# A change to a kernel

A Trainium2 kernel in raw Bass. Each change is traced through the code before it is run; then its result is given, and at the end why.

## The inputs

The reference program's inputs, by name, type and shape:

~~~text
x: float32 [1250, 768]
src: int32 [20000]
dst: int32 [20000]
edge_type_3: int32 [20000]
node_type_3: int32 [1250]
L0_gnn_norm_g: float32 [768]
L0_gnn_norm_b: float32 [768]
L0_gnn_W1: float32 [768, 768]
L0_gnn_a_src1: float32 [4, 192]
L0_gnn_a_dst1: float32 [4, 192]
L0_gnn_b1: float32 [768]
L0_gnn_W2: float32 [768, 192]
L0_gnn_a_src2: float32 [2, 96]
L0_gnn_a_dst2: float32 [2, 96]
L0_gnn_b2: float32 [192]
L0_gnn_Wu: float32 [960, 768]
L0_gnn_bu: float32 [768]
L1_gnn_W1: float32 [768, 768]
L1_gnn_b1: float32 [768]
L1_gnn_W2: float32 [768, 768]
L1_gnn_b2: float32 [768]
L2_gnn_W1: float32 [768, 1024]
L2_gnn_a_src1: float32 [4, 256]
L2_gnn_a_dst1: float32 [4, 256]
L2_gnn_b1: float32 [1024]
L2_gnn_g1: float32 [1024]
L2_gnn_be1: float32 [1024]
L2_gnn_Wr1: float32 [768, 1024]
L2_gnn_br1: float32 [1024]
L2_gnn_W2: float32 [1024, 768]
L2_gnn_a_src2: float32 [1, 768]
L2_gnn_a_dst2: float32 [1, 768]
L2_gnn_b2: float32 [768]
L2_gnn_g2: float32 [768]
L2_gnn_be2: float32 [768]
L2_gnn_Wr2: float32 [1024, 768]
L2_gnn_br2: float32 [768]
L3_gnn_node_emb: float32 [3, 128]
L3_gnn_w_rel1: float32 [3, 896, 896]
L3_gnn_w_root1: float32 [896, 896]
L3_gnn_b1: float32 [896]
L3_gnn_w_rel2: float32 [3, 896, 768]
L3_gnn_w_root2: float32 [896, 768]
L3_gnn_b2: float32 [768]
L3_gnn_w_rel3: float32 [3, 768, 768]
L3_gnn_w_root3: float32 [768, 768]
L3_gnn_b3: float32 [768]
~~~

## The kernel

This version passes the check below. Parts that the changes do not touch are left out, as marked.

~~~python
import collections
from contextlib import ExitStack
import numpy as np
import concourse.bass as bass
import concourse.mybir as mybir
F32 = mybir.dt.float32
F32R = mybir.dt.float32r
F16 = mybir.dt.float16
BF16 = mybir.dt.bfloat16
I32 = mybir.dt.int32
U16 = mybir.dt.uint16
ALU = mybir.AluOpType
ACT = mybir.ActivationFunctionType
AX = mybir.AxisListType.X
RMAX = bass.bass_isa.ReduceOp.max
P = 125
NT = 10
N = P * NT
D = 768
# ... lines 20 to 22 left out
REL = 3
# ... lines 24 to 29 left out
NEG = -1.0e30
# ... lines 31 to 34 left out
PITCH = P + 1
# ... lines 36 to 48 left out
class Kernel:
    N_CONSTS = 11
    def __init__(self, nc, ctx):
        def sb(name, shape, dt):
            return ctx.enter_context(nc.sbuf_tensor(name, shape, dt))
        self.psum = ctx.enter_context(nc.psum_tensor("psum", [128, 8, BANK], F32))
        self.ident = sb("ident", [128, 128], F32)
# ... lines 56 to 61 left out
        self.low_row = sb("low_row", [128, 1], F32)
        self.low_three = sb("low_three", [128, 1], F32)
# ... lines 64 to 70 stand in the diff
            return ctx.enter_context(nc.sbuf_tensor(name, shape, dt))
        def sem(name):
            return signals.new(name)
# ... lines 74 to 101 left out
        turned = sem("cm_turned")
# ... lines 103 to 108 left out
        ps = k.psum
        with nc.Block(no_gpsimd_drain=True) as block:
            @block.sync
# ... lines 112 to 117 stand in the diff
                    for r in range(REL):
                        sp.dma_start(k.c_dram[r][:, :, cols], k.counts[:, :, r, cols]).then_inc(k.c_out, 16)
# ... lines 120 to 134 left out
            def _(dve):
                n = [0]
                def step(ins):
                    n[0] += 1
                    ins.then_inc(chain, 1)
                    dve.wait_ge(chain, n[0])
# ... lines 141 to 159 left out
                dve.wait_ge(turned, 1)
# ... lines 161 to 234 left out
            def _(act):
                act.sem_inc(acc_free, 2)
                def copy_tile(n, v):
# ... lines 238 to 244 left out
                    act.copy(k.degrees[:, :, bass.ds(n * J, J)], sums).then_inc(acc_free, 1)
# ... lines 246 to 250 left out
def constants(nc, k):
    with nc.Block(no_gpsimd_drain=True) as block:
        @block.gpsimd
        def _(pool):
            pool.memset(k.ident[:], 0.0).then_inc(k.consts, 1)
# ... lines 256 to 263 left out
            pool.tensor_copy(k.ident16[:], k.ident[:]).then_inc(k.consts, 1)
# ... lines 265 to 272 left out
def finish_counts(nc, k):
    with ExitStack() as ctx:
        signals = ctx.enter_context(Signals(nc))
        def sb(name, shape, dt):
            return ctx.enter_context(nc.sbuf_tensor(name, shape, dt))
# ... lines 278 to 284 stand in the diff
        degree = sb("degree", [P, REL + 1, NT], F32)
        some = sb("some", [P, REL, NT], F32)
        summed = sem("fc_summed")
        link_ready = sem("fc_link_ready")
# ... lines 289 to 291 left out
        turned = sem("fc_turned")
        mask_out = sem("fc_mask_out")
        ps = k.psum
        ps16 = k.psum[:].bitcast(BF16)
        flat = k.ctot[:].rearrange("p b n -> p (b n)")
        diag = flat[:, :(NT - 1) * (N + P)].rearrange("p (b w) -> p b w", b=NT - 1)[:, :, :P]
        last_diag = flat[:, (NT - 1) * (N + P):]
        with nc.Block(no_gpsimd_drain=True) as block:
            @block.sync
            def _(sp):
                for r in range(REL):
                    sp.dma_start(k.c_dram[r][:, :, 4 * N // 5:], k.counts[:, :, r, 4 * N // 5:]).then_inc(k.c_out, 16)
# ... lines 304 to 312 left out
            def _(dve):
                steps = [0]
                def step(ins):
# ... lines 316 to 326 stand in the diff
                dve.tensor_tensor(k.inv[:, 0:REL], degree[:, 0:REL], some[:], ALU.mult)
                step(dve.tensor_scalar(degree[:, REL], deg[:, 0], 1.0, None, ALU.add))
                step(dve.tensor_tensor(degree[:, REL], degree[:, REL], deg[:, 1], ALU.add))
                step(dve.tensor_tensor(degree[:, REL], degree[:, REL], deg[:, 2], ALU.add))
                step(dve.tensor_reduce(widest[:], degree[:, REL], AX, ALU.max))
                dve.wait_ge(maxed, 1)
# ... lines 333 to 358 stand in the diff
            def _(pe):
                for i in range(NT):
                    for h in range(2):
                        n = 2 * i + h
                        pe.wait_ge(link_ready, NT)
                        if n >= 2:
                            pe.wait_ge(mask_out, n - 1)
# ... lines 366 to 368 left out
                        ins.then_inc(turned, 1)
def turn_rows(nc, k, tag, width, rows, ht, ln=False, relu=False, gain=None, extra=(), x_out=None, relu2=None,
              emb=None, ht2=None, gain2=None, size=128, low=None, table=None, bias=None):
    two_rounds = bool(relu2) or ht2 is not None
    wide = width + (emb[0].shape[1] if emb else 0)
    kb = (wide + size - 1) // size
    halves = (kb + 3) // 4
    with ExitStack() as ctx:
        signals = ctx.enter_context(Signals(nc))
        def sb(name, shape, dt):
            return ctx.enter_context(nc.sbuf_tensor(f"{tag}_{name}", shape, dt))
        def sem(name):
            return signals.new(f"{tag}_{name}")
        in_place = rows.shape[0] == P
        rs = rows if in_place else sb("rows", [P, NT, width], F32)
        behind = sb("behind", [P, NT, wide - width], F32) if emb else None
        add = sb("add", [P, 2, width], F32) if extra else None
        gb = sb("gb", [P, 2, width], F32) if gain or gain2 else None
        def piece(t, q):
# ... lines 388 to 390 left out
            if in_place and len(rows.shape) == 4:
                ch = rows.shape[3] // size * size
# ... lines 393 to 403 left out
        rstd = sb("rstd", [P, NT], F32)
# ... lines 405 to 407 left out
        gained = sem("gained")
# ... lines 409 to 414 left out
        turned = sem("turned")
# ... lines 416 to 431 left out
            table = sb("table", [P, emb[0].shape[0], emb[0].shape[1]], F32)
            emb_in = sem("emb_in")
        tables = EmbTables(nc, k, ctx, signals, *table) if table else None
        with nc.Block(no_gpsimd_drain=True) as block:
# ... lines 436 to 583 left out
            def _(act):
                roots = [0]
                def root_of(t):
                    roots[0] += 1
                    act.wait_ge(var_ready, roots[0])
                    act.activation(rstd[:, t:t + 1], mv[:, t, 1:2], ACT.Sqrt, bias=k.eps[0:P, 0:1]).then_inc(root, 1)
                def take(out, n, t):
                    for h in range(halves):
                        act.wait_ge(turned, n * halves + h + 1)
# ... lines 593 to 615 left out
            def _(pe):
                n = 0
                for t in range(NT + 2):
                    if tables and 1 <= t < 5:
                        tables.multiply(pe, (2 * t - 2, 2 * t - 1))
                    for o, tile in turned_at(t):
                        pe.wait_ge(rows_ready, n + 1)
                        for h in range(halves):
# ... lines 624 to 627 left out
                            for b in range(4 * h, min(kb, 4 * h + 4)):
                                w = min(size, wide - size * b)
                                ins = pe.transpose(k.psum[0:w, 2 * (n % 2) + h, (b - 4 * h) * P:(b - 4 * h + 1) * P],
# ... lines 631 to 641 stand in the diff
    R = 3
    with ExitStack() as ctx:
        signals = ctx.enter_context(Signals(nc))
        def sb(name, shape, dt=F32):
# ... lines 646 to 655 stand in the diff
        mv = sb("mv", [P, 2, NT, 2])
        rstd = sb("rstd", [P, 2, NT])
        less = sb("less", [P, 2, NT])
# ... lines 659 to 667 stand in the diff
        var2 = sem("var2")
        root1 = sem("root1")
# ... lines 670 to 677 left out
        y_made = sem("y_made")
# ... lines 679 to 681 left out
        turned = sem("turned")
# ... lines 683 to 685 left out
        def row(t):
            return rs[:, t, :, :span] if padded else rs[:, t, :width]
# ... lines 688 to 703 left out
        with nc.Block(no_gpsimd_drain=True) as block:
            @block.sync
            def _(sp):
                if own:
# ... lines 708 to 714 stand in the diff
                    tables.load(sp)
                for i in range(NT + 2):
                    t = i - 2
                    if t >= 0 and x_out is not None:
                        sp.wait_ge(y_made, t + 1)
# ... lines 720 to 731 stand in the diff
                    tables.finish(sp)
            @block.gpsimd
            def _(pool):
                if kind == "gain":
                    for t in range(NT):
                        pool.wait_ge(r_in[t % 2], 16 * (t // 2 + 1))
                        pool.wait_ge(clipped, t + 1)
# ... lines 739 to 752 stand in the diff
                def mean1(t):
                    dve.wait_ge(stat1, t + 1)
                    dve.bn_aggr(mv[:, 0, t], st1[:, t].rearrange("p h s -> p (h s)")).then_inc(var1, 1)
                def inverse1(t):
                    dve.wait_ge(root1, t + 1)
                    dve.reciprocal(rstd[:, 0, t:t + 1], rstd[:, 0, t:t + 1]).then_inc(inv1, 1)
                def minus1(t):
# ... lines 760 to 767 stand in the diff
                def shift1(t):
# ... lines 769 to 776 stand in the diff
                                                 ALU.add).then_inc(shifted, 1)
                def stats2(t):
                    dve.wait_ge(y_made, t + 1)
# ... lines 780 to 785 left out
                def inverse2(t):
                    dve.wait_ge(root2, t + 1)
                    dve.reciprocal(rstd[:, 1, t:t + 1], rstd[:, 1, t:t + 1]).then_inc(inv2, 1)
                def minus2(t):
                    dve.wait_ge(inv2, t + 1)
# ... lines 791 to 797 stand in the diff
                    dve.scalar_tensor_tensor(ring[:, t % R], row(t), mv[:, 1, t, 0:1], gb[:, 0], ALU.subtract,
                                             ALU.mult).then_inc(scaled2, 1)
# ... lines 800 to 849 left out
            def _(act):
                n = 0
                def take(o, t):
                    for h in range(halves):
                        act.wait_ge(turned, n * halves + h + 1)
# ... lines 855 to 858 left out
                for i in range(last):
                    if i < NT:
                        act.wait_ge(var1, i + 1)
                        act.activation(rstd[:, 0, i:i + 1], mv[:, 0, i, 1:2], ACT.Sqrt, bias=k.eps[0:P, 0:1]).then_inc(root1, 1)
                    t = i - 1
                    if 0 <= t < NT and kind in ("plain", "both"):
                        act.wait_ge(less1, t + 1)
                        act.activation(row(t), row(t), ACT.Relu, bias=less[:, 0, t:t + 1],
                                       scale=rstd[:, 0, t:t + 1]).then_inc(y_made, 1)
# ... lines 868 to 912 left out
    def __init__(self, w, to, bias=None, count=None, pre=None, post=None, fin=None, out=None, x=None, v=None,
                 dots=(), at=None):
        self.dots, self.at = dots, at
        self.w, self.to, self.bias, self.count, self.pre, self.post = w, to, bias, count, pre, post
        self.fin, self.out, self.x, self.v = fin, out, x, v
class Rows:
    def __init__(self, nc, k, ctx, tag, heads, d_row=True):
        def sb(name, shape):
            return ctx.enter_context(nc.sbuf_tensor(f"{tag}_{name}", shape, F32))
        def sem(name):
            return ctx.enter_context(nc.semaphore(f"{tag}_{name}"))
        self.s_row = sb("s_row", [P, N])
        self.d_row = sb("d_row", [P, 2, 2, N]) if d_row else None
        self.wide = sb("wide", [P, heads, NT])
# ... lines 927 to 938 left out
def split_products(nc, k, tag, blocks, jobs, relations=False, scores=None, v_bias=None, rows=None):
    kb = len(blocks)
# ... lines 941 to 947 left out
    with ExitStack() as ctx:
        signals = ctx.enter_context(Signals(nc))
        def sb(name, shape, dt):
            return ctx.enter_context(nc.sbuf_tensor(f"{tag}_{name}", shape, dt))
        def sem(name):
            return signals.new(f"{tag}_{name}")
# ... lines 954 to 968 left out
            fin = sb("fin", [P, 2, cw], F32)
        bias = sb("bias", [P, cw], F32) if biased else None
# ... lines 971 to 1002 left out
        x_in = [sem(f"x_in{n}") for n in range(2)]
        stored = [sem(f"stored{n}") for n in range(2)]
        ps = k.psum
# ... lines 1006 to 1011 left out
        with nc.Block(no_gpsimd_drain=True) as block:
# ... lines 1013 to 1091 left out
                def split_w(j):
                    if j >= 2:
                        pool.wait_ge(mm_done, NT * (j - 1))
                    for b, (_, _, rows) in enumerate(blocks):
                        n = j * kb + b
                        raw = w_raw[0:rows, n % RAW, :width(j)]
                        pool.wait_ge(raw_in[n % RAW], 16 * (n // RAW + 1))
                        pool.tensor_copy(w_hi[0:rows, j % 2, b, :width(j)], raw).then_inc(hi_made, 1)
                        pool.wait_ge(hi_made, n - kb + 1)
                        pool.tensor_tensor(w_lo[0:rows, j % 2, b, :width(j)], raw,
                                           w_hi[0:rows, j % 2, b, :width(j)].bitcast(F32), ALU.subtract).then_inc(lo_made, 1)
# ... lines 1103 to 1113 left out
                def add_bias(j):
                    job = jobs[j]
                    if job.at is None:
                        return
                    before = sum(len(q.dots) for q in jobs[:j]) * 2 * NT
                    nh, cn = job.v.shape[2], job.v.shape[3]
                    row = shift_row[:, job.at:job.at + nh * cn].rearrange("p (h c) -> p h c", h=nh)
                    for t in range(NT):
                        pool.wait_ge(dotted, before + 2 * len(job.dots) * (t + 1))
                        pool.tensor_tensor(job.v[:, t], job.v[:, t], row, ALU.add).then_inc(shifted, 1)
# ... lines 1124 to 1303 left out
            def _(pe):
                ng = len(row_groups())
                large = flag(pe, k, tag) if aggs else None
                def bank_read(j, m):
                    if jobs[j].to != "acc":
                        pe.wait_ge(act_read, m + 1 - NT * sum(q.to == "acc" for q in jobs[:j]))
                    if jobs[j].to != "v":
                        pe.wait_ge(dve_read, m + 1 - NT * sum(q.to == "v" for q in jobs[:j]))
# ... lines 1312 to 1345 left out
                for j, job in enumerate(jobs):
# ... lines 1347 to 1358 left out
                    if job.to == "agg":
                        pe.wait_ge(dve_read, NT * sum(q.to != "v" for q in jobs[:j + 1]))
# ... lines 1361 to 1365 left out
                        with pe.Fori(1, NT // 2) as i:
                            for u in range(2):
# ... lines 1368 to 1374 stand in the diff
    NE, LOOK = slots, 2
    n_banks = 6 if fill else 8
    rows_at = [0, 1, 2]
    chunks = parts.shape[2] // heads
    places, used = [], 0
    for _, _, wide in passes:
# ... lines 1381 to 1399 left out
    def inverses(p):
        wide = passes[p][2]
# ... lines 1402 to 1412 left out
    ps = k.psum
    n_inverses = len(inverses(0))
    jobs, blocks, when = fill if fill else ((), (), {})
    kb, fw = len(blocks), max([j.w.shape[1] for j in jobs], default=0)
    RING, RAWS = kb + 2, 2
    n_tiles = NT * len(jobs)
# ... lines 1419 to 1423 left out
    with ExitStack() as ctx:
        signals = ctx.enter_context(Signals(nc))
        def sb(name, shape, dt):
            return ctx.enter_context(nc.sbuf_tensor(f"{tag}_{name}", shape, dt))
        def sem(name):
            return signals.new(f"{tag}_{name}")
# ... lines 1430 to 1438 left out
        if diag is None and not given:
            diag = sb("diag", [P, 2, NT, P], F32)
# ... lines 1441 to 1446 left out
        if jobs:
            f_bias = sb("f_bias", [P, sum(j.w.shape[1] for j in jobs)], F32)
            f_more = sb("f_more", [P, more.shape[0]], F32) if more is not None else None
            w_raw = sb("w_raw", [128, RAWS, fw], F32)
            w_hi = sb("w_hi", [128, RING, fw], F32R)
            w_lo = sb("w_lo", [128, RING, fw], F32R)
# ... lines 1453 to 1458 stand in the diff
        diag_made = sem("diag_made")
        row_done = sem("row_done")
# ... lines 1461 to 1476 left out
        f_bias_in = sem("f_bias_in")
# ... lines 1478 to 1480 left out
        w_used = sem("w_used")
        l_hi_made = sem("l_hi_made")
# ... lines 1483 to 1488 stand in the diff
            return passes[m // NT][0]
        with nc.Block(no_gpsimd_drain=True) as block:
            @block.sync
            def _(sp):
                def read_s(h):
                    sp.wait_ge(topped, topped_by(h - 1))
                    sp.dma_start(s_row[:], rows.s_dram[h].partition_broadcast(P)).then_inc(s_in, 16)
                def read_wide(h):
                    if h >= 2:
                        sp.wait_ge(scored, NT * (h - 1))
                    sp.dma_start(d_row[:, h % 2, 0], rows.wide_dram[h].partition_broadcast(P)).then_inc(wide_in[h % 2], 16)
# ... lines 1500 to 1503 left out
                def read_rest(h):
# ... lines 1505 to 1507 left out
                    sp.dma_start(d_row[:, h % 2, 1], rows.rest_dram[h].partition_broadcast(P)).then_inc(rest_in[h % 2], 16)
                def load_w(n):
                    j, b = divmod(n, kb)
                    if n >= RAWS:
# ... lines 1512 to 1517 stand in the diff
                    sp.dma_start(jobs[j].out.rearrange("(t p) f -> p t f", p=P)[:, t],
                                 fin[:, f % 2, :jobs[j].w.shape[1]]).then_inc(stored[f % 2], 16)
                left = max(1, given)
                if given:
                    sp.wait_ge(rows.cols_written, 32 * given)
                if given and not early:
                    sp.dma_start(d_row[:, 0, 0], rows.wide_dram[0].partition_broadcast(P)).then_inc(wide_in[0], 16)
                    sp.wait_ge(rows.rest_written, 16)
                    sp.dma_start(d_row[:, 0, 1], rows.rest_dram[0].partition_broadcast(P)).then_inc(rest_in[0], 16)
                for n in range(RAWS if jobs else 0):
                    load_w(n)
                if vec is not None:
                    sp.dma_start(vec[:], bias.partition_broadcast(P)).then_inc(vec_in, 16)
                at = 0
                for j in jobs:
                    sp.dma_start(f_bias[:, at:at + j.w.shape[1]], j.bias.partition_broadcast(P)).then_inc(f_bias_in, 16)
# ... lines 1534 to 1541 stand in the diff
                    sp.wait_ge(cols_made, 2)
                    for dst, src in ((rows.s_dram, s_col), (rows.wide_dram, d_wide)):
                        sp.dma_start(dst[left:].rearrange("h (t p) -> p h t", p=P), src[:, left:],
                                     allow_slow_non_contiguous=True).then_inc(written, 16)
                    sp.wait_ge(written, 32)
                if not given and heads > 1:
                    read_s(1)
                    read_wide(1)
# ... lines 1550 to 1555 stand in the diff
                        if j + 1 < len(jobs) and t == NT - 1:
                            for b in range(4, kb):
                                load_w(kb * (j + 1) + b)
                    h, b = divmod(s, NT)
# ... lines 1560 to 1570 left out
                for n in range(2 if jobs else 0):
                    sp.wait_ge(stored[n], 16 * ((n_tiles + 1 - n) // 2))
# ... lines 1573 to 1579 stand in the diff
                    if n >= RING:
                        j, b = divmod(n - RING, kb)
# ... lines 1582 to 1584 left out
                            pool.wait_ge(filled, NT * (j + 1))
                    pool.tensor_copy(w_hi[:, n % RING, :w], raw).then_inc(w_hi_made, 1)
# ... lines 1587 to 1592 stand in the diff
                def step(ins):
                    n[0] += 1
                    ins.then_inc(chain, 1)
                    dve.wait_ge(chain, n[0])
                def make_diag(col, m):
                    if m >= 2:
                        dve.wait_ge(row_done, 3 * (m - 1))
                    dve.tensor_tensor(diag[:, m % 2], k.ident[0:P, 0:P].unsqueeze(1).broadcast_to([P, NT, P]),
                                      col.unsqueeze(2).broadcast_to([P, NT, P]), ALU.mult).then_inc(diag_made, 1)
                tops = [0]
                def largest(h, t):
                    if given and h == 1:
                        dve.wait_ge(rows.s_in, 32)
                    elif h:
                        dve.wait_ge(s_in, 16 * (h - 1 if given else h))
# ... lines 1608 to 1664 left out
                def split_low(f):
# ... lines 1666 to 1671 left out
                    src = blocks[0][0]
                    dve.tensor_tensor(l_lo[:, f % 2], src[:, 0:kb, t * P:(t + 1) * P], l_hi[:, f % 2].bitcast(F32),
                                      ALU.subtract).then_inc(l_lo_made, 1)
                def finish(f):
                    j = f // NT
# ... lines 1677 to 1689 stand in the diff
                for c in range(1, chunks):
                    step(ins)
                    ins = dve.tensor_tensor(cols[:], cols[:], by_head[:, :, :, c], ALU.add)
                step(ins)
# ... lines 1694 to 1696 left out
                dve.tensor_scalar(d_wide[:, given:], d_col[:, given:], 1.0 - SLOPE, None, ALU.mult).then_inc(cols_made, 1)
# ... lines 1698 to 1746 left out
            def _(act):
                def row(r):
                    dst = s_row[:] if r == 0 else d_row[:, 0, r - 1]
                    for q, (lo, hi) in enumerate(thirds):
                        m = 3 * r + q
                        act.wait_ge(row_done, m + 1)
                        act.copy(dst[:, lo:hi], ps[0:P, rows_at[q], 0:hi - lo]).then_inc(row_out, 1)
# ... lines 1754 to 1800 left out
                def row(r):
                    pe.wait_ge(diag_made, r + 1)
                    flat = diag[:, r % 2].rearrange("p t n -> p (t n)")
                    for q, (lo, hi) in enumerate(thirds):
                        if r:
                            pe.wait_ge(row_out, 3 * (r - 1) + q + 1)
                        pe.matmul(ps[0:P, rows_at[q], 0:hi - lo], k.ones[0:P, 0:P], flat[:, lo:hi],
                                  start=True, stop=True).then_inc(row_done, 1)
# ... lines 1809 to 1858 left out
    def __init__(self, kb, width, group, rels, bias, root=None, emb=False, counts=None, rows=None, pre=None,
                 post=None, fin=None, x=None, out=None):
        self.kb, self.width, self.rels, self.bias, self.root, self.emb = kb, width, rels, bias, root, emb
        self.counts, self.rows, self.pre, self.post = counts, rows, pre, post
        self.fin, self.x, self.out = fin, x, out
        self.natural = fin is not None
        self.groups = []
        at = 0
# ... lines 1867 to 1874 left out
        at, w = self.groups[g]
# ... lines 1876 to 1880 left out
    def __init__(self, kind, layer, g, r, c, v=None, unit=None, chunk=None, piece=None, job=None):
        self.kind, self.layer, self.g, self.r, self.c = kind, layer, g, r, c
# ... lines 1883 to 1913 left out
        def sb(name, shape, dt):
            return ctx.enter_context(nc.sbuf_tensor(f"{tag}_{name}", shape, dt))
        def sem(name):
            return signals.new(f"{tag}_{name}")
# ... lines 1918 to 1928 left out
        scale = sb("scale", [128, 2, span], F32)
# ... lines 1930 to 1933 left out
        fin = sb("fin", [P, 2, cw], F32) if spare is None else spare[1]
# ... lines 1935 to 1957 left out
        x_in = [sem(f"x_in{n}") for n in range(2)]
# ... lines 1959 to 1969 left out
        ps = k.psum
# ... lines 1971 to 1982 left out
        after = {}
        last_acc = {}
        counts = collections.Counter()
# ... lines 1986 to 2143 left out
                def split_w(job, b0, b1):
                    for b in range(b0, b1):
                        n = piece_kb[job][0] + b
                        _, w = weight(job, b)
                        slot = n % w_slots
                        raw = w_raw[:, n % raw_slots, :w]
                        pool.wait_ge(raw_in[n % raw_slots], 16 * (n // raw_slots + 1))
                        if n >= w_slots:
                            for signal, value in released(n - w_slots):
                                pool.wait_ge(signal, value)
                        pool.tensor_copy(w_hi[:, slot, :w], raw).then_inc(whi_made, 1)
                        pool.wait_ge(whi_made, n + 1)
                        pool.tensor_tensor(w_lo[:, slot, :w], raw, w_hi[:, slot, :w].bitcast(F32),
                                           ALU.subtract).then_inc(w_made, 1)
# ... lines 2158 to 2469 left out
class EmbTables:
    BANK0 = 4
    def __init__(self, nc, k, ctx, signals, emb, root_w, rel_w, ew_dram):
        def sb(name, shape, dt):
            return ctx.enter_context(nc.sbuf_tensor(f"et_{name}", shape, dt))
# ... lines 2475 to 2488 left out
    def load(self, sp):
# ... lines 2490 to 2492 left out
        for n, w in enumerate(self.weights):
            sp.dma_start(self.raw[:, n], w[D:D + 128]).then_inc(self.raw_in[n], 16)
# ... lines 2495 to 2521 left out
def build(nc, a, out):
    def dram(name, shape, dt=F32):
        return nc.dram_tensor(name, shape, dt, kind="Internal").ap()
    x_dram = dram("x_dram", (N, D))
    act_dram = dram("act_dram", (N, 1024))
    res_dram = dram("res_dram", (N, 1024))
    w = {n.replace("_gnn_", "_"): v for n, v in a.items()}
    with ExitStack() as ctx:
        def keep(name, shape, dt, scope=None):
            return (scope or ctx).enter_context(nc.sbuf_tensor(name, shape, dt))
# ... lines 2532 to 2538 left out
        k.parts = keep("parts", [P, 2, 4, NT], F32)
        graph = ExitStack()
        graph_at = nc.sbuf_base
        k.ctot = keep("ctot", [P, NT, N], U16, graph)
        k.mask = keep("mask", [P, NT, N], BF16, graph)
# ... lines 2544 to 2550 stand in the diff
        def chunks(n, size):
            return [slice(c, c + size) for c in range(0, n, size)]
        def gat(tag, heads, ch, size, blocks, w_in, a_src, a_dst, v, v_bias=None, rows=None):
# ... lines 2554 to 2561 left out
        with ExitStack() as s:
            h_t = keep("h0_t", [128, 6, N], F32, s)
            with ExitStack() as s1:
                v1_at = (nc.sbuf_usable_end - NT * 2 * 97 * 4) // 32 * 32
                with ExitStack() as s2:
                    v = keep("v0", [P, NT, 4, 193], F32, s2)
                    with ExitStack() as s4:
                        rows0 = Rows(nc, k, s4, "r0", 4, d_row=False)
# ... lines 2570 to 2576 stand in the diff
                    v1 = nc.alloc_sbuf_tensor_at("v1", [P, NT, 2, 97], F32, offset=v1_at)
                    y_t = keep("y0_t", [96, 8, N], F32, s2)
                    turn_rows(nc, k, "t1", D, v, y_t, size=96, bias=w["L0_b1"])
                    gat("1", 2, 96, 192, columns(y_t, D, 96), w["L0_W2"], w["L0_a_src2"], w["L0_a_dst2"], v1)
# ... lines 2581 to 2595 left out
        wide = D + 128
        top = (nc.sbuf_usable_end - 7 * N * 4) // 32 * 32
        h3_hi = nc.alloc_sbuf_tensor_at("h3_hi", [128, 7, N], F32R, offset=graph_at)
        with ExitStack() as s:
            v = keep("v2", [P, NT, 4, 257], F32, s)
            with ExitStack() as s1:
# ... lines 2602 to 2604 left out
                gat("5", 4, 256, 256, columns(h_t), w["L2_W1"], w["L2_a_src1"], w["L2_a_dst1"], v, w["L2_b1"], rows=rows2)
                attention(nc, k, "g2", 4, 256, v, k.parts[:, :, 0:4], rows=rows2, given=3, slots=4,
                          fill=([Job(w["L2_Wr1"][:, c], "acc", bias=w["L2_br1"][c], out=res_dram[:, c])
                                 for c in chunks(1024, 256)], columns(h_t),
                                {NT * h + b: 3 if b == 9 else 1 for h in range(4) for b in range(2, NT)}))
            flat = v[:].rearrange("p t h c -> p (t h c)")
            v3 = flat[:, :NT * (D + 1)].rearrange("p (t h c) -> p t h c", t=NT, h=1)
            with ExitStack() as s1:
# ... lines 2613 to 2628 stand in the diff
            keep("h3_place", [128, 7, N], F32, s)
            spare = [nc.alloc_sbuf_tensor_at(f"spare{n}", [P, 2, 384], F32, offset=(at + 6 * N * 4 + 31) // 32 * 32)
                     for n, at in enumerate((graph_at, top))]
            counts = [k.c_dram[r] for r in range(REL)]
# ... lines 2633 to 2667 left out
~~~

## The check

Each version is built for the chip and then run in the instruction-level simulator with its race detector on. The run must end, and the outputs must be finite and agree with the reference within bounds. A version can fail by a data race, a semaphore race, a deadlock, NaN or inf, wrong values, a read of memory that it has not written, or a refusal by the build. The simulator fills memory that was never written with NaN and refuses most reads of bytes that still belong to an earlier tile.

## Change 1, to the kernel above

~~~diff
--- before.py
+++ after.py
@@ -64,7 +64,9 @@
         self.c_out = ctx.enter_context(nc.semaphore("c_out"))
         self.inv_out = ctx.enter_context(nc.semaphore("inv_out"))
         self.consts = ctx.enter_context(nc.semaphore("consts"))
-def count_matrices(nc, k, src, dst, etype):
+        self.x_in = ctx.enter_context(nc.semaphore("x_in"))
+        self.gain_in = ctx.enter_context(nc.semaphore("gain_in"))
+def count_matrices(nc, k, src, dst, etype, x, x_rows, gain, gain_rows):
     with ExitStack() as ctx:
         signals = ctx.enter_context(Signals(nc))
         def sb(name, shape, dt):
@@ -112,6 +114,10 @@
             def _(sp):
                 for n, a in enumerate((src, dst, etype)):
                     sp.dma_start(edges_i[:, n], a.rearrange("(h c e) -> c h e", h=2, e=P)).then_inc(edges_in, 16)
+                for n, a in enumerate(gain):
+                    sp.dma_start(gain_rows[:, n], a.partition_broadcast(P)).then_inc(k.x_in, 16)
+                for t in range(NT):
+                    sp.dma_start(x_rows[:, t], x.rearrange("(t p) f -> p t f", p=P)[:, t]).then_inc(k.x_in, 16)
                 for g in range(4):
                     cols = slice(g * N // 5, (g + 1) * N // 5)
                     sp.wait_ge(acc_free, 2 + TILES // 5 * (g + 1))
@@ -278,7 +284,6 @@
         def sem(name):
             return signals.new(name)
         linked = sb("linked", [P, NT, N], BF16)
-        of_node = sb("of_node", [P, REL, N], F32)
         deg = sb("deg", [P, REL, NT], F32)
         widest = sb("widest", [P, 1], F32)
         widest_all = sb("widest_all", [P, 1], F32)
@@ -316,11 +321,21 @@
                     steps[0] += 1
                     ins.then_inc(deg_chain, 1)
                     dve.wait_ge(deg_chain, steps[0])
-                step(dve.tensor_tensor(of_node[:].rearrange("p r (t n) -> p (r t) n", n=P),
+                dve.tensor_tensor(k.ctot[:], k.counts[:, :, 0], k.counts[:, :, 1], ALU.add).then_inc(summed, 1)
+                dve.wait_ge(summed, 1)
+                dve.tensor_tensor(k.ctot[:], k.ctot[:], k.counts[:, :, 2], ALU.add).then_inc(summed, 1)
+                dve.wait_ge(summed, 2)
+                dve.tensor_tensor(diag, diag, k.ident[0:P, 0:P].unsqueeze(1).broadcast_to([P, NT - 1, P]),
+                                  ALU.add).then_inc(summed, 1)
+                dve.tensor_tensor(last_diag, last_diag, k.ident[0:P, 0:P], ALU.add).then_inc(summed, 1)
+                dve.wait_ge(summed, 4)
+                for b in range(NT):
+                    dve.tensor_scalar(linked[:, b], k.ctot[:, b], 1.0, None, ALU.min).then_inc(link_ready, 1)
+                step(dve.tensor_tensor(k.degrees[:].rearrange("p r (t n) -> p (r t) n", n=P),
                                        k.degrees[:].rearrange("p r (t n) -> p (r t) n", n=P),
                                        k.ident[0:P, 0:P].unsqueeze(1).broadcast_to([P, REL * NT, P]), ALU.mult))
                 step(dve.tensor_reduce(deg[:].rearrange("p r t -> p (r t)"),
-                                       of_node[:].rearrange("p r (t n) -> p (r t) n", n=P), AX, ALU.add))
+                                       k.degrees[:].rearrange("p r (t n) -> p (r t) n", n=P), AX, ALU.add))
                 step(dve.tensor_scalar(degree[:, 0:REL], deg[:], 1.0, None, ALU.max))
                 step(dve.tensor_scalar(some[:], deg[:], 1.0, None, ALU.min))
                 step(dve.reciprocal(degree[:, 0:REL], degree[:, 0:REL]))
@@ -333,26 +348,16 @@
                 step(dve.tensor_scalar(widest_all[:], widest_all[:], -float(EXACT), 0.0, ALU.add, ALU.max))
                 step(dve.tensor_scalar(widest_all[:], widest_all[:], 1.0, None, ALU.min))
                 step(dve.tensor_copy(k.large[:], widest_all[0:1]))
-                dve.tensor_tensor(k.ctot[:], k.counts[:, :, 0], k.counts[:, :, 1], ALU.add).then_inc(summed, 1)
-                dve.wait_ge(summed, 1)
-                dve.tensor_tensor(k.ctot[:], k.ctot[:], k.counts[:, :, 2], ALU.add).then_inc(summed, 1)
-                dve.wait_ge(summed, 2)
-                dve.tensor_tensor(diag, diag, k.ident[0:P, 0:P].unsqueeze(1).broadcast_to([P, NT - 1, P]),
-                                  ALU.add).then_inc(summed, 1)
-                dve.tensor_tensor(last_diag, last_diag, k.ident[0:P, 0:P], ALU.add).then_inc(summed, 1)
-                dve.wait_ge(summed, 4)
-                for b in range(NT):
-                    dve.tensor_scalar(linked[:, b], k.ctot[:, b], 1.0, None, ALU.min).then_inc(link_ready, 1)
-                for i in range(NT):
-                    for h in range(2):
-                        dve.wait_ge(turned, 2 * i + h + 1)
-                        dve.tensor_scalar(k.mask[:, i, h * 5 * P:(h + 1) * 5 * P].rearrange("p (b s) -> p b s", s=P),
-                                          ps16[0:P, h, 0:5 * PITCH].rearrange("p (b s) -> p b s", s=PITCH)[:, :, :P],
-                                          -1.0, -NEG, ALU.add, ALU.mult).then_inc(mask_out, 1)
                 dve.wait_ge(root, 1)
                 dve.reciprocal(k.inv[:, REL], degree[:, REL]).then_inc(deg_chain, 1)
             @block.scalar
             def _(act):
+                for i in range(NT):
+                    for h in range(2):
+                        act.wait_ge(turned, 2 * i + h + 1)
+                        act.activation(k.mask[:, i, h * 5 * P:(h + 1) * 5 * P].rearrange("p (b s) -> p b s", s=P),
+                                       ps16[0:P, h, 0:5 * PITCH].rearrange("p (b s) -> p b s", s=PITCH)[:, :, :P],
+                                       ACT.Copy, bias=NEG, scale=-NEG).then_inc(mask_out, 1)
                 act.wait_ge(deg_chain, 9)
                 act.activation(degree[:, REL], degree[:, REL], ACT.Sqrt).then_inc(root, 1)
             @block.tensor
@@ -631,11 +636,12 @@
                                                    piece(tile, b), k.ident[0:P, 0:P])
                             ins.then_inc(turned, 1)
                         n += 1
-def norm_rows(nc, k, tag, width, rows, ht, kind, gain=None, res=None, x=None, x_out=None, ht2=None, low=None, table=None):
+def norm_rows(nc, k, tag, width, rows, ht, kind, gain=None, res=None, x_out=None, ht2=None, low=None, table=None, given=None,
+              gain_given=None):
     kb = width // 128
     halves = 2
     second = kind in ("both", "next")
-    own = rows.shape[0] != P
+    own = given is None and rows.shape[0] != P
     padded = not own and len(rows.shape) == 4
     n_st = rows.shape[2] if padded else 2
     span = width // n_st
@@ -646,10 +652,10 @@
             return ctx.enter_context(nc.sbuf_tensor(f"{tag}_{name}", shape, dt))
         def sem(name):
             return signals.new(f"{tag}_{name}")
-        rs = sb("rows", [P, NT, width]) if own else rows
-        gb = sb("gb", [P, 2, width]) if gain else None
-        add_r = sb("add_r", [P, 2, width]) if res is not None else None
-        add_x = sb("add_x", [P, 2, width]) if x is not None else None
+        rs = given if given is not None else sb("rows", [P, NT, width]) if own else rows
+        gb = gain_given if gain_given is not None else sb("gb", [P, 2, width]) if gain else None
+        RES = 4 if kind == "next" else 2
+        add_r = sb("add_r", [P, RES, width]) if res is not None else None
         ring = sb("ring", [P, R, width]) if second else None
         st1 = sb("st1", [P, NT, n_st, 6])
         st2 = sb("st2", [P, NT, 2, 6])
@@ -659,9 +665,7 @@
         tables = EmbTables(nc, k, ctx, signals, *table) if table else None
         loaded = [sem(f"loaded{t}") for t in range(NT)] if own else []
         gained = sem("gained")
-        r_in = [sem(f"r_in{n}") for n in range(2)]
-        x_in = [sem(f"x_in{n}") for n in range(2)]
-        both_in = sem("both_in")
+        r_in = [sem(f"r_in{n}") for n in range(RES)]
         stat1 = sem("stat1")
         stat2 = sem("stat2")
         var1 = sem("var1")
@@ -708,7 +712,7 @@
                     src = rows.rearrange("(t p) f -> p t f", p=P)
                     for t in range(NT):
                         sp.dma_start(rs[:, t, :width], src[:, t]).then_inc(loaded[t], 16)
-                if gain:
+                if gain and gain_given is None:
                     for n, a in enumerate(gain):
                         sp.dma_start(gb[:, n], a.partition_broadcast(P)).then_inc(gained, 16)
                 if tables:
@@ -720,12 +724,10 @@
                         sp.dma_start(x_out.rearrange("(t p) f -> p t f", p=P)[:, t], row(t)).then_inc(stored, 16)
                     if tables and i == 8:
                         tables.store(sp)
-                    if i < NT and res is not None:
+                    if i < NT and res is not None and kind == "gain":
                         if i >= 2:
                             sp.wait_ge(y_made, i - 1)
                         sp.dma_start(add_r[:, i % 2], res.rearrange("(t p) f -> p t f", p=P)[:, i]).then_inc(r_in[i % 2], 16)
-                    if i < NT and x is not None:
-                        sp.dma_start(add_x[:, i % 2], x.rearrange("(t p) f -> p t f", p=P)[:, i]).then_inc(x_in[i % 2], 16)
                 if x_out is not None:
                     sp.wait_ge(stored, 16 * NT)
                 if tables:
@@ -739,14 +741,17 @@
                         pool.tensor_tensor(row(t), row(t), like(add_r[:, t % 2]), ALU.add).then_inc(y_made, 1)
                 if kind == "next":
                     for t in range(NT):
-                        pool.wait_ge(r_in[t % 2], 16 * (t // 2 + 1))
-                        pool.wait_ge(x_in[t % 2], 16 * (t // 2 + 1))
-                        pool.tensor_tensor(add_r[:, t % 2], add_r[:, t % 2], add_x[:, t % 2], ALU.add).then_inc(both_in, 1)
+                        if t >= RES:
+                            pool.wait_ge(y_made, t - RES + 1)
+                        pool.dma_start(add_r[:, t % RES],
+                                       res.rearrange("(t p) f -> p t f", p=P)[:, t]).then_inc(r_in[t % RES], 16)
             @block.vector
             def _(dve):
                 def stats1(t):
                     if own:
                         dve.wait_ge(loaded[t], 16)
+                    elif given is not None and t == 0:
+                        dve.wait_ge(k.x_in, 16 * (NT + 2))
                     for q in range(n_st):
                         ins = dve.bn_stats(st1[:, t, q], rs[:, t, q, :span] if padded else rs[:, t, q * span:(q + 1) * span])
                     ins.then_inc(stat1, 1)
@@ -760,8 +765,13 @@
                     dve.wait_ge(inv1, t + 1)
                     dve.scalar_tensor_tensor(less[:, 0, t:t + 1], mv[:, 0, t, 0:1], -1.0, rstd[:, 0, t:t + 1],
                                              ALU.mult, ALU.mult).then_inc(less1, 1)
+                def gains_here():
+                    if gain_given is None:
+                        dve.wait_ge(gained, 32)
+                    elif given is None:
+                        dve.wait_ge(k.gain_in, 32)
                 def scale1(t):
-                    dve.wait_ge(gained, 32)
+                    gains_here()
                     dve.wait_ge(var1, t + 1)
                     dve.scalar_tensor_tensor(row(t), row(t), mv[:, 0, t, 0:1], like(gb[:, 0]), ALU.subtract,
                                              ALU.mult).then_inc(scaled, 1)
@@ -769,8 +779,8 @@
                     dve.wait_ge(scaled, t + 1)
                     dve.wait_ge(inv1, t + 1)
                     if kind == "next":
-                        dve.wait_ge(both_in, t + 1)
-                        dve.scalar_tensor_tensor(row(t), row(t), rstd[:, 0, t:t + 1], add_r[:, t % 2], ALU.mult,
+                        dve.wait_ge(r_in[t % RES], 16 * (t // RES + 1))
+                        dve.scalar_tensor_tensor(row(t), row(t), rstd[:, 0, t:t + 1], add_r[:, t % RES], ALU.mult,
                                                  ALU.add).then_inc(y_made, 1)
                     else:
                         dve.scalar_tensor_tensor(row(t), row(t), rstd[:, 0, t:t + 1], like(gb[:, 1]), ALU.mult,
@@ -791,7 +801,7 @@
                     dve.scalar_tensor_tensor(less[:, 1, t:t + 1], mv[:, 1, t, 0:1], -1.0, rstd[:, 1, t:t + 1],
                                              ALU.mult, ALU.mult).then_inc(less2, 1)
                 def scale2(t):
-                    dve.wait_ge(gained, 32)
+                    gains_here()
                     dve.wait_ge(var2, t + 1)
                     if t >= R:
                         dve.wait_ge(turned, halves * (order.index((1, t - R)) + 1))
@@ -1368,7 +1378,8 @@
                                 a = 2 * i + a0 + u
                                 pe.wait_ge(acc_made, a - 1)
                                 spread(j, a, u)
-def attention(nc, k, tag, heads, ch, v, parts, rows=None, given=0, bias=None, diag=None, slots=6, e=None, fill=(), more=None):
+def attention(nc, k, tag, heads, ch, v, parts, rows=None, given=0, bias=None, diag=None, slots=6, e=None, fill=(), more=None,
+              fill_x=None, ahead_in=None):
     cw = min(ch, 256)
     passes = [(h, 0, ch + 1) for h in range(heads)] if heads > 1 else [(0, 512, 257), (0, 0, 256), (0, 256, 256)]
     total = NT * len(passes)
@@ -1453,6 +1464,8 @@
             l_hi = sb("l_hi", [128, 2, kb, P], F32R)
             l_lo = sb("l_lo", [128, 2, kb, P], F32R)
             fin = sb("fin", [P, 2, fw], F32)
+            XR = 3
+            x_bias = sb("x_bias", [P, XR, fw], F32) if fill_x is not None else None
         ones_set = sem("ones_set")
         chain = sem("chain")
         cols_made = sem("cols_made")
@@ -1483,6 +1496,9 @@
         l_lo_made = sem("l_lo_made")
         filled = sem("filled")
         fin_made = sem("fin_made")
+        x_read = [sem(f"x_read{n}") for n in range(3)]
+        bias_whole = sem("bias_whole")
+        x_made = sem("x_made")
         stored = [sem(f"stored{n}") for n in range(2)]
         thirds = [(0, 500), (500, 1000), (1000, N)]
         def head(m):
@@ -1512,6 +1528,14 @@
                         sp.wait_ge(w_made, n - RAWS + 1)
                     sp.dma_start(w_raw[:, n % RAWS, :jobs[j].w.shape[1]],
                                  jobs[j].w[128 * b:128 * (b + 1)]).then_inc(raw_in[n % RAWS], 16)
+                def load_x(f):
+                    if fill_x is None or f >= n_tiles:
+                        return
+                    j, t = divmod(f, NT)
+                    at = sum(q.w.shape[1] for q in jobs[:j])
+                    sp.dma_start(x_bias[:, f % XR, :jobs[j].w.shape[1]],
+                                 fill_x.rearrange("(t p) f -> p t f", p=P)[:, t, at:at + jobs[j].w.shape[1]]).then_inc(
+                                     x_read[f % XR], 16)
                 def store(f):
                     j, t = divmod(f, NT)
                     sp.wait_ge(fin_made, f + 1)
@@ -1534,8 +1558,13 @@
                     at += j.w.shape[1]
                 if more is not None:
                     sp.dma_start(f_more[:], more.partition_broadcast(P)).then_inc(f_bias_in, 16)
+                for f in range(XR if jobs else 0):
+                    load_x(f)
                 for n in range(RAWS, kb):
                     load_w(n)
+                if ahead_in is not None:
+                    for n, a in enumerate(ahead_in[1]):
+                        sp.dma_start(ahead_in[0][:, n], a.partition_broadcast(P)).then_inc(k.gain_in, 16)
                 if given:
                     read_wide(1)
                 if left < heads:
@@ -1550,6 +1579,7 @@
                 for s in range(total):
                     for f in at_step[s - 1]:
                         store(f)
+                        load_x(f + XR)
                         j, t = divmod(f, NT)
                         if j + 1 < len(jobs) and t in (4, 5, 6, 7):
                             load_w(kb * (j + 1) + t - 4)
@@ -1573,7 +1603,7 @@
             @block.gpsimd
             def _(pool):
                 pool.memset(v[:, :, :, ch:], 1.0).then_inc(ones_set, 1)
-                for n in range(kb * len(jobs)):
+                def split_w(n):
                     w = jobs[n // kb].w.shape[1]
                     raw = w_raw[:, n % RAWS, :w]
                     pool.wait_ge(raw_in[n % RAWS], 16 * (n // RAWS + 1))
@@ -1587,6 +1617,22 @@
                     pool.wait_ge(w_hi_made, n + 1)
                     pool.tensor_tensor(w_lo[:, n % RING, :w], raw, w_hi[:, n % RING, :w].bitcast(F32),
                                        ALU.subtract).then_inc(w_made, 1)
+                def add_bias(f):
+                    j = f // NT
+                    at = sum(q.w.shape[1] for q in jobs[:j])
+                    wide = jobs[j].w.shape[1]
+                    if f == 0:
+                        pool.wait_ge(f_bias_in, 16 * (len(jobs) + 1))
+                        pool.tensor_tensor(f_bias[:], f_bias[:], f_more[:], ALU.add).then_inc(bias_whole, 1)
+                        pool.wait_ge(bias_whole, 1)
+                    pool.wait_ge(x_read[f % XR], 16 * (f // XR + 1))
+                    pool.tensor_tensor(x_bias[:, f % XR, :wide], x_bias[:, f % XR, :wide], f_bias[:, at:at + wide],
+                                       ALU.add).then_inc(x_made, 1)
+                for j in range(len(jobs)):
+                    for b in range(kb):
+                        split_w(kb * j + b)
+                    for t in range(NT if fill_x is not None else 0):
+                        add_bias(NT * j + t)
             @block.vector
             def _(dve):
                 n = [0]
@@ -1677,13 +1723,16 @@
                     w = jobs[j].w.shape[1]
                     at = sum(q.w.shape[1] for q in jobs[:j])
                     dve.wait_ge(filled, f + 1)
-                    if f == 0:
-                        dve.wait_ge(f_bias_in, 16 * (len(jobs) + (more is not None)))
-                    if f == 0 and more is not None:
-                        step(dve.tensor_tensor(f_bias[:], f_bias[:], f_more[:], ALU.add))
+                    if fill_x is not None:
+                        dve.wait_ge(x_made, f + 1)
+                        plus = x_bias[:, f % XR, :w]
+                    else:
+                        if f == 0:
+                            dve.wait_ge(f_bias_in, 16 * len(jobs))
+                        plus = f_bias[:, at:at + w]
                     if f >= 2:
                         dve.wait_ge(stored[f % 2], 16 * (f // 2))
-                    dve.tensor_tensor(fin[:, f % 2, :w], ps[0:P, 6 + f % 2, :w], f_bias[:, at:at + w],
+                    dve.tensor_tensor(fin[:, f % 2, :w], ps[0:P, 6 + f % 2, :w], plus,
                                       ALU.add).then_inc(fin_made, 1)
                 by_head = parts.rearrange("p a (h c) t -> p a h c t", c=chunks)
                 ins = dve.tensor_copy(cols[:], by_head[:, :, :, 0])
@@ -2544,7 +2593,11 @@
         with ExitStack() as s:
             k.counts = keep("counts", [P, NT, REL, N], U16, s)
             k.degrees = keep("degrees", [P, REL, N], F32, s)
-            count_matrices(nc, k, a["src"], a["dst"], a["edge_type_3"])
+            x_at = (nc.sbuf_usable_end - (NT + 2) * D * 4) // 32 * 32
+            x_rows = nc.alloc_sbuf_tensor_at("x_rows", [P, NT, D], F32, offset=x_at)
+            norm_gain = nc.alloc_sbuf_tensor_at("norm_gain", [P, 2, D], F32, offset=x_at + NT * D * 4)
+            count_matrices(nc, k, a["src"], a["dst"], a["edge_type_3"], a["x"], x_rows,
+                           (w["L0_norm_g"], w["L0_norm_b"]), norm_gain)
             finish_counts(nc, k)
         def columns(t, rows=D, size=128):
             return [(t, b, min(size, rows - size * b)) for b in range((rows + size - 1) // size)]
@@ -2570,7 +2623,7 @@
                         with ExitStack() as s3:
                             xn_t = keep("xn_t", [128, 6, N], F32, s3)
                             norm_rows(nc, k, "t0", D, a["x"], h_t, "both", ht2=xn_t,
-                                      gain=(w["L0_norm_g"], w["L0_norm_b"]))
+                                      gain=(w["L0_norm_g"], w["L0_norm_b"]), given=x_rows, gain_given=norm_gain)
                             gat("0", 4, 192, 384, columns(xn_t), w["L0_W1"], w["L0_a_src1"], w["L0_a_dst1"], v,
                                 rows=rows0)
                         attention(nc, k, "g0", 4, 192, v, k.parts[:, :, 0:4], rows=rows0, given=2)
@@ -2613,16 +2666,18 @@
                 h1_t = keep("h21_t", [128, 8, N], F32, s1)
                 norm_rows(nc, k, "t6", 1024, v, h1_t, "gain", gain=(w["L2_g1"], w["L2_be1"]), res=res_dram)
                 gat("6", 1, D, 256, columns(h1_t, 1024), w["L2_W2"], w["L2_a_src2"], w["L2_a_dst2"], v3)
+                gain3 = keep("gain3", [P, 2, D], F32, s1)
                 spare_rows = flat[:, NT * (D + 1):NT * (D + 1) + 2 * N].rearrange("p (a t n) -> p a t n", a=2, t=NT)
                 when = {NT * p + b: 1 for p in range(3) for b in range(1, 7)}
                 when.update({-1: 6, NT - 1: 3, 2 * NT - 1: 3})
                 attention(nc, k, "g3", 1, D, v3, k.parts[:, :, 0:3], bias=w["L2_b2"], diag=spare_rows, slots=5,
                           e=k.mask[:].rearrange("p t n -> p (t n)").bitcast(F32).rearrange("p (s n) -> p s n", n=N),
                           fill=([Job(w["L2_Wr2"][:, c], "acc", bias=w["L2_br2"][c], out=res_dram[:, c])
-                                 for c in chunks(D, 256)], columns(h1_t, 1024), when), more=w["L2_be2"])
+                                 for c in chunks(D, 256)], columns(h1_t, 1024), when), more=w["L2_be2"], fill_x=x_dram,
+                          ahead_in=(gain3, (w["L2_g2"], w["L2_be2"])))
             h3_lo = nc.alloc_sbuf_tensor_at("h3_lo", [128, 7, N], F32R, offset=top)
             norm_rows(nc, k, "t7", D, v3[:, :, 0, :D], h3_hi, "next", gain=(w["L2_g2"], w["L2_be2"]),
-                      res=res_dram[:, :D], x=x_dram, x_out=x_dram, low=h3_lo,
+                      res=res_dram[:, :D], x_out=x_dram, low=h3_lo, gain_given=gain3,
                       table=(w["L3_node_emb"], w["L3_w_root1"], w["L3_w_rel1"], ew_dram))
         graph.close()
         with ExitStack() as s:
~~~

### Trace

1. Hunks in order.
- `Kernel`: semaphores `x_in`, `gain_in`.
- `count_matrices`: SP adds 2 gain and 10 row DMAs on `k.x_in`.
- `finish_counts`: drops `of_node`; masks `k.degrees` in place; the `ctot`/`linked` work moves first on DVE; the mask evacuation moves from DVE to ACT.
- `norm_rows`: adds `given` and `gain_given`; `add_x` goes; `add_r` has 4 slots for "next", filled by Pool DMAs; waits change.
- `attention`: adds `x_bias` (3 slots), `x_read`, `x_made`, `bias_whole`, Pool `add_bias`, and the `ahead_in` load on `k.gain_in`.
- `build`: `x_rows` and `norm_gain` at the top of SBUF; `gain3` kept in `s1`; calls for t0, g3 and t7.

2. Early x load. `x_at` lies (10+2)·768·4 = 36,864 bytes below the usable end. Do later tensors reach it? The visible graph phase is ctot 25,000, mask 25,000, counts 75,000, degrees 15,000, linked 25,000: 165,000, and 201,864 with x. Usable space is about 212,992, leaving roughly 11,100 for constants and small tiles; removing the 15,000 of `of_node` is what makes this fit. The temporaries of `count_matrices` are left out, so that total cannot be formed. At t0: graph 50,000, h0_t 30,000, v0 30,880, s_row 5,000, xn_t 30,000, ring 9,216, in all about 155,100, well below `x_at`. `v1` overlaps the top but is only used later.

3. Is `x_rows` ready for t0? 12 DMAs give 192; `stats1(0)` waits `k.x_in, 16 * (NT + 2)` = 192, the full count of every one. `gains_here` waits on nothing when both are given, but it runs on DVE after that wait. `a["x"]` has two dims, so `padded` is False, `n_st` = 2, span 384. Closed.

4. `finish_counts` order. DVE makes `link_ready` 10, PE transposes, ACT waits `turned` 2i+h+1 and raises `mask_out`; PE for n waits `mask_out` n-1. At n=2 that is 1: bank 0 was read. At n=19 it is 18: tile 17, the earlier user of bank 1, is done. So PE and ACT hold different banks. ACT then waits `deg_chain` 9: the steps are product, reduce, max, min, reciprocal, three adds, reduce, nine as before. DVE needs `root` only at its end. No cycle.

5. The ACT operand: a bf16 PSUM read is legal at element alignment. The Trainium skill's ScalarE page gives scale and bias as immediates in one single-rounding fma: 1·1e30 - 1e30 = 0, and 0 gives -1e30, the old values. `k.degrees` is multiplied in place over one identical pattern, and the reduce follows the `step` wait.

6. Pool order in g3. kb = 8, RING = 10, RAWS = 2, 30 tiles. Pool splits blocks 0-7, then adds bias 0-9, then splits block 8. Can SP starve it? `load_x` 0, 1, 2 precede the loop. After `store(6)` SP issues `load_x(9)`, then `load_w(10)`, which waits `w_made` ≥ 9, that is block 8. Pool needs x 9 first: already issued. `x_read[0]` for f=9 must reach 64, after f = 0, 3, 6, 9. It proceeds. At f=9, `load_w(12)` needs block 10 split, which needs `w_used` 1: true after `store(9)`. At f=16, `load_x(19)` precedes `load_w(18)` likewise. `when` sums to 6+18+3+3 = 30. No deadlock in the printed lines.

7. `x_bias` reuse: `load_x(f+3)` follows `fin_made` f+1, which follows DVE's read, which follows `x_made`. Slot order is closed. `f_bias_in` is awaited at 64 for 3+1 DMAs; `bias_whole` orders the Pool add. For g2 `more` is None and DVE waits 64 for four jobs.

8. t7 residual: Pool for t=4 waits `y_made` 1, meaning slot 0 was consumed; for t=9 it waits 6, meaning tile 5 was consumed. DVE waits `r_in[t % 4]` at 16·(t//4+1). With x folded into `res_dram`, whose stores SP awaited at the end of g3, values and order hold. `x_out` overwrites `x_dram` after its last reader, g3.

9. `gain3`: who owns its bytes in t7? `gain3 = keep("gain3", [P, 2, D], F32, s1)` comes after `h1_t` in `s1`. The t7 call stands after that `with` block, at the indent of `h3_lo`. So `s1` is closed, `gain3` is released, and the allocator's base is back at the start of `h1_t`. Let that be 0: `h1_t` was 8·1250·4 = 40,000, so `gain3` is 40,000 to 46,144.

10. Does t7 allocate over it? Rows are in place and `gb` is not allocated. `add_r` 4·768·4 = 12,288; `ring` 9,216, to 21,504; `st1` and `st2` 480 each, to 22,464; `mv`, `rstd`, `less` 320, to about 22,800. Then `EmbTables` with `raw[:, n]` for each weight: `multiply` takes pieces 0 to 7 in t = 1..4, which suggests four weights of two 512-wide banks, so raw would be 4·1024·4 = 16,384, reaching about 39,200 if it stands first. `tables.store` sends results to `ew_dram`; an SBUF tile for them of the same width would span about 39,200 to 55,500, across `gain3`. The exact allocations in lines 2475-2488 are left out, but raw plus results and the embedding operands exceed the 17,200 bytes remaining.

11. What orders those writes with the gain reads? DVE reads `gb[:, 0]` in `scale1(t)` from t=0 to the last. `tables.load(sp)` issues at block start with no wait on DVE; its results are evacuated in the same trips. `k.gain_in` 32 only proves the gains arrived. None of the printed waits orders a table write behind the last `scale1`. A DMA, Pool or ACT write into those bytes races. Unlike `x_rows`, `gain3` has no fixed place outside the stack.

12. Weighing: the x load, the mask move, the Pool order and the residual ring all close on printed lines. The released `gain3`, read throughout t7 while new tables are laid from the same base, does not. The expected first report is unordered access between a table tile's write and DVE's gain read; wrong values come second, and a pass remains only if the unseen table tiles stop short of 40,000.

Verdict before the run: it fails with a data race (chance of passing: 24 in 100).

### Result

The version failed with a data race.

~~~text
RaceCondition: Single-core race (core 0)
WRITE(et_high) without proper synchronization with prior op READ(gain3) which is DVE instruction #2516, but this WRITE is only synchronized with DVE instructions through #2512.
Prior Instruction I-20349 : DVE TensorScalarPtr wait:S[t7_var1]>=3 out=[dt.float32@v2_set+1538:[[10280, 125], [1, 768]]] in=[dt.float32@v2_set+1538:[[10280, 125], [1, 768]], dt.float32@t7_mv_set+4:[[40, 125], [1, 1]], dt.float32@gain3_set:[[1536, 125], [1, 768]]] op0=AluOpType.subtract reverse0=False op1=AluOpType.mult reverse1=False apply_transpose=False is_tensor_scalar_addr=False is_scalar_tensor_tensor=True is_tensor_tensor_scan=False negate_second_output=False  update:S[t7_scaled]++1
Current Instruction I-20597 : ACT TensorCopy wait:S[et_product]>=2 out=[dt.float32r@et_high_set+448:[[3584, 6], [1, 448]]] in=[dt.float32@psum_set+2560:[[4096, 6], [1, 448]]]  update:S[et_high_made]++1
~~~

## Trying a fix

Steps 9 to 11 found this: `gain3` is released with `s1`. Here ACT's write to `et_high` is ordered only through DVE #2512, while `scale1` reads `gain3` at #2516. Its bytes must stay owned through t7, so it moves into `s`, below `h1_t`.

~~~diff
--- before.py
+++ after.py
@@ -2663,9 +2663,9 @@
             flat = v[:].rearrange("p t h c -> p (t h c)")
             v3 = flat[:, :NT * (D + 1)].rearrange("p (t h c) -> p t h c", t=NT, h=1)
+            gain3 = keep("gain3", [P, 2, D], F32, s)
             with ExitStack() as s1:
                 h1_t = keep("h21_t", [128, 8, N], F32, s1)
                 norm_rows(nc, k, "t6", 1024, v, h1_t, "gain", gain=(w["L2_g1"], w["L2_be1"]), res=res_dram)
                 gat("6", 1, D, 256, columns(h1_t, 1024), w["L2_W2"], w["L2_a_src2"], w["L2_a_dst2"], v3)
-                gain3 = keep("gain3", [P, 2, D], F32, s1)
                 spare_rows = flat[:, NT * (D + 1):NT * (D + 1) + 2 * N].rearrange("p (a t n) -> p a t n", a=2, t=NT)
                 when = {NT * p + b: 1 for p in range(3) for b in range(1, 7)}
~~~

The t7 tables now start above `gain3`. In t7 its 6,144 bytes plus 12,288 for `add_r` equal the old `gb`, `add_r` and `add_x`, 18,432, and g3's total is unchanged. Only t6 and gat 6 carry 6,144 bytes more; the products' tiles are partly left out, so a refusal for space is possible. A later fault that the first report hid is the other risk. Chance of passing: 85 in 100.

The patched version passed the check.

The run confirms that `gain3` kept in `s` ends the report; it was not run on a chip. The patch cures the fault and keeps the early load, giving up 6,144 bytes during t6 and gat 6. "Only t6 and gat 6 carry 6,144 bytes more" mixes baselines: against the failing version t7 also holds them. Letting t7 load its own `gb` would also mend it, without the early load.

## Why change 1 failed

The deciding rule comes from the code: a tile owns its bytes until its scope closes, and closing it orders nothing behind the old reads. In the starting kernel `norm_rows` held `gb` beside `EmbTables`.

A chip could be harmed too. The Trainium skill's overview page says engines run in parallel and order only through semaphores, so table products could serve as gains on those partitions (not run).

The trace in hindsight. The forecast was right. Step 9 decided it, by noticing that t7 stands outside `s1`; step 11 added that no printed wait orders a table write behind the gain reads.

Step 10 has a false width: "two 512-wide banks", hence "4·1024·4 = 16,384" and results from 39,200 to 55,500. The message shows pieces of 448 columns and an `et_high` row of 3584 elements, 14,336 bytes. If the raw tile has the same row and `et_high` stands directly after it (neither is printed), `et_high` would start near 37,100 and end near 51,500, still across 40,000 to 46,144.

Step 10 rested on left-out lines 2475-2488 and said so; the result settles whether a table tile reaches `gain3`. Step 2's space total and step 6's Pool order rested partly on unseen lines; the patched version shares both and passed.

To carry over. When a change moves a buffer out of the routine that uses it so as to load it early, check whether the scope it is kept in is still open at its last reader. If it is not, check what is allocated from the freed base and what orders those writes behind the last reads.
